# A change to a kernel

A Trainium2 kernel in Tile for eight cores. Each change is traced through the code before it is run; then its result is given, and at the end why.

## The inputs

From the reference program:

~~~python
kernel_name = 'mk_xattn_ffn_d1_seqx_r4_647808'
~~~

The reference program's inputs, by name, type and shape, before any split over the cores:

~~~text
x: bfloat16 [64, 128, 256]
ctx_1024: bfloat16 [64, 128, 256]
L0_xattn_igate_w: bfloat16 [8, 768]
L0_xattn_igate_b: bfloat16 [8]
L0_xattn_fgate_w: bfloat16 [8, 768]
L0_xattn_fgate_b: bfloat16 [8]
L0_xattn_ln_scale: bfloat16 [256]
L0_ffn_w1: bfloat16 [1024, 256]
L0_ffn_conv_w: bfloat16 [1024, 1, 3]
L0_ffn_conv_b: bfloat16 [1024]
L0_ffn_w2: bfloat16 [256, 1024]
~~~

## The kernel

This version passes the check below.

~~~python
import math
import ml_dtypes
import numpy as np
from concourse import bass, mybir
from concourse.libnrt import PhysicalAddress
from concourse.replica_groups import get_dma_mask_from_physical, logical_to_physical_core_id
AX = ("core_a", "core_b", "hbm")
BF = mybir.dt.bfloat16
F32 = mybir.dt.float32
F16 = mybir.dt.float16
I16 = mybir.dt.int16
ALU = mybir.AluOpType
ACT = mybir.ActivationFunctionType
AXL = mybir.AxisListType
ET = mybir.EngineType
NB = 8
GB = 4
FB = 2
NP = NB // FB
NH = 8
DH = 32
D = 256
HID = 1024
MAGIC = 1536.0
def input_shard_spec():
    return {"x": (AX, None, None), "ctx_1024": (AX, None, None)}
def _merge(*gens):
    todo = []
    for order, chunks in enumerate(gens):
        for i, c in enumerate(chunks):
            todo.append(((i + 0.5) / len(chunks), order, c))
    for _, _, c in sorted(todo, key=lambda t: (t[0], t[1])):
        c()
def kernel(tc, ins, outs):
    nc = tc.nc
    V, S, G, T = nc.vector, nc.scalar, nc.gpsimd, nc.tensor
    x, ctx, out = ins["x"], ins["ctx_1024"], outs[0]
    bf = ml_dtypes.bfloat16
    r = np.arange(128)
    head = np.array([4 * (n % 2) + 2 * (n // 4) + (n // 2) % 2 for n in range(NH)])
    maskh = (r[:, None] % 8 == head[None, :]).astype(np.float32)
    negm = np.where(r[:, None] <= r[None, :], 0.0, -1e30)
    cls = (r // 8) % 4
    sel = np.stack([cls == 3, cls < 2, (cls == 2) * 1.0 - (cls == 3) * 1.0, cls == 1, (cls > 1) * -1.0, (cls == 0) * 1.0 - (cls == 1) * 1.0], 1)
    c_all = nc.inline_tensor(np.concatenate([
        np.concatenate([np.eye(128), maskh, negm], 1).astype(bf),
        np.concatenate([np.eye(128), sel], 1).astype(np.float32).view(bf),
        np.eye(128).astype(np.float16).view(bf)], 1))
    cpool = tc.tile_pool(name="const", bufs=1)
    wpool = tc.tile_pool(name="work", bufs=2)
    ppool = tc.tile_pool(name="psum", bufs=2, space=bass.MemoryType.PSUM)
    dpool = tc.tile_pool(name="dram", bufs=1, space=bass.MemoryType.DRAM)
    with cpool as cp, wpool as wp, ppool as pp, dpool as dp:
        def aux(shape, dt, name):
            return pp.tile(shape, dt, name=name, tag="aux", bufs=2)
        cst = cp.tile([128, 660], BF, name="cst")
        idb, mskh, neg = cst[:, 0:128], cst[:, 128:136], cst[:, 136:264]
        cft = cst[:, 264:532].bitcast(F32)
        idh = cst[:, 532:660].bitcast(F16)
        idf = cft[:, 0:128]
        alp, bet, gam, alp2, bet2, gam2 = (cft[:, 128 + i:129 + i] for i in range(6))
        xa = [cp.tile([128, n, D], BF, name=f"xa{i}") for i, n in enumerate((FB, FB, 2 * FB))]
        ca = [cp.tile([128, n, D], BF, name=f"ca{i}") for i, n in enumerate((FB, FB, 2 * FB))]
        xs = [xa[0][:], xa[1][:], xa[2][:, 0:FB], xa[2][:, FB:2 * FB]]
        cx = [ca[0][:], ca[1][:], ca[2][:, 0:FB], ca[2][:, FB:2 * FB]]
        xr = x[:, :, :].rearrange("b p d -> p b d")
        cr = ctx[:, :, :].rearrange("b p d -> p b d")
        wgr = cp.tile([64, 768], BF, name="wgr")
        gbr = cp.tile([128, 2], BF, name="gbr")
        w1s = cp.tile([128, 8, D], BF, name="w1s")
        w2s = cp.tile([128, 2, HID], BF, name="w2s")
        cbb = cp.tile([128, 8], BF, name="cbb")
        lnb = cp.tile([128, D], BF, name="lnb")
        cwd = dp.tile([3, HID], BF, name="cwd")
        cwb = cp.tile([128, 3, HID], BF, name="cwb")
        ld = nc.sync.dma_start
        def load(i, lo, hi):
            ld(out=xa[i][:], in_=xr[:, lo:hi])
            ld(out=ca[i][:], in_=cr[:, lo:hi])
        load(0, 0, FB)
        ld(out=cst[:], in_=c_all[:, :])
        for i, nm in enumerate(("igate", "fgate")):
            src = ins[f"L0_xattn_{nm}_w"][:, :].unsqueeze(0).to_broadcast([4, 8, 768])
            ld(out=wgr[32 * i:32 * i + 32, :], in_=src)
        load(1, FB, 2 * FB)
        for i, nm in enumerate(("igate", "fgate")):
            src = ins[f"L0_xattn_{nm}_b"][:].rearrange("(o n u) -> o n u", o=1, u=1).to_broadcast([16, 8, 1])
            ld(out=gbr[:, i:i + 1], in_=src)
        ld(out=w1s[:], in_=ins["L0_ffn_w1"][:, :].rearrange("(m p) d -> p m d", p=128))
        ld(out=cwd[:], in_=ins["L0_ffn_conv_w"][:, :, :].rearrange("h o j -> (o j) h"))
        load(2, 2 * FB, 4 * FB)
        ld(out=lnb[:], in_=ins["L0_xattn_ln_scale"][:].rearrange("(o n) -> o n", o=1).to_broadcast([128, D]))
        ld(out=cwb[:].rearrange("p j h -> p (j h)"), in_=cwd[:].rearrange("j h -> (j h)").rearrange("(o n) -> o n", o=1).to_broadcast([128, 3 * HID]))
        ld(out=cbb[:], in_=ins["L0_ffn_conv_b"][:].rearrange("(m p) -> p m", p=128))
        ld(out=w2s[:], in_=ins["L0_ffn_w2"][:, :].rearrange("(m p) d -> p m d", p=128))
        S.preload_act_table_set("natural_log_exp_and_others")
        ones = cp.tile([128, 128], BF, name="ones")
        G.memset(ones[:], 1.0)
        onesf = cp.tile([128, 128], F32, name="onesf")
        G.memset(onesf[:], 1.0)
        mhalf = cp.tile([128, 2], F32, name="mhalf")
        G.memset(mhalf[:], -0.5)
        lnc = cp.tile([128, 1], F32, name="lnc")
        G.memset(lnc[:], 0.5 * math.log(DH))
        epsc = cp.tile([128, 1], F32, name="epsc")
        G.memset(epsc[:], 1e-5)
        mag = cp.tile([128, 1], F32, name="mag")
        G.memset(mag[:], -MAGIC)
        vaug = [cp.tile([128, FB, NH, DH + 2], BF, name=f"vaug{g}") for g in range(NP)]
        for t in vaug:
            G.memset(t[:, :, :, DH:DH + 1], 1.0)
            G.memset(t[:, :, :, DH + 1:DH + 2], -1.0)
        xqTs = [cp.tile([128, 2, FB, 130], BF, name=f"xqT{g}") for g in range(2)]
        for t in xqTs:
            G.memset(t[:, :, :, 0:1], 0.0)
            G.memset(t[:, :, :, 129:130], 0.0)
        cbf = cp.tile([128, 8], F32, name="cbf")
        wg = cp.tile([128, 6, 64], BF, name="wg")
        gbf = cp.tile([128, 2], F32, name="gbf")
        def gate_weights():
            pw = aux([128, 6, 64], BF, "pw")
            for k in range(6):
                T.transpose(pw[:, k], wgr[:, k * 128:(k + 1) * 128], idb[0:64, 0:64])
            S.copy(wg[:], pw[:])
        qT = [cp.tile([128, FB, 2, 128], BF, name=f"qT{g}") for g in range(NP)]
        kT = [cp.tile([128, FB, 2, 128], BF, name=f"kT{g}") for g in range(NP)]
        lnq = {}
        def ln1(g):
            h = {}
            def ctxt():
                pt = pp.tile([128, FB, 2, 128], BF, name="pt", tag="mm")
                for f in range(FB):
                    for k in range(2):
                        T.transpose(pt[:, f, k], cx[g][:, f, k * 128:(k + 1) * 128], idb)
                S.copy(kT[g][:], pt[:])
            def stats():
                mv = wp.tile([128, FB, 2], F32, name="mv1")
                st = wp.tile([128, FB, 6], F32, name="st1")
                for f in range(FB):
                    V.bn_stats(st[:, f], xs[g][:, f])
                for f in range(FB):
                    V.bn_aggr(mv[:, f], st[:, f])
                rs = wp.tile([128, FB], F32, name="rs1")
                if g < 2:
                    S.activation(rs[:], mv[:, :, 1], ACT.Ln, bias=epsc[:])
                    S.activation(rs[:], rs[:], ACT.Exp, scale=-0.5)
                else:
                    G.tensor_scalar(rs[:], mv[:, :, 1], 1e-5, 0.0, op0=ALU.add, op1=ALU.add)
                    G.tensor_tensor(rs[:], rs[:], mhalf[:], op=ALU.pow)
                h["mv"], h["rs"] = mv, rs
            def apply():
                q = wp.tile([128, FB, D], BF, name="q")
                for f in range(FB):
                    V.tensor_scalar(q[:, f], xs[g][:, f], h["mv"][:, f, 0:1], h["rs"][:, f:f + 1], op0=ALU.subtract, op1=ALU.mult)
                h["q"] = q
            def trans():
                q = h["q"]
                pt = pp.tile([128, FB, 2, 128], BF, name="pt", tag="mm")
                for f in range(FB):
                    for k in range(2):
                        T.transpose(pt[:, f, k], q[:, f, k * 128:(k + 1) * 128], idb)
                S.copy(qT[g][:], pt[:])
            def va():
                G.tensor_copy(vaug[g][:, :, :, 0:DH], cx[g].rearrange("p f (h e) -> p f h e", h=NH))
            return [ctxt, stats, apply, trans, va]
        Dm = [cp.tile([128, 2, 2, FB, 256], BF, name=f"Dm{g}") for g in range(NP)]
        en = [cp.tile([128, GB, NH], F32, name=f"en{g}") for g in range(2)]
        def gates(g):
            h = {}
            def c0():
                if g == 0:
                    V.tensor_copy(gbf[:], gbr[:])
                pz = aux([128, 2, 128], F32, "pz")
                for ty in (1, 0):
                    for k in range(6):
                        for bb in range(GB):
                            T.matmul(pz[32 * bb:32 * bb + 32, ty], lhsT=wg[:, k, 32 * ty:32 * ty + 32], rhs=(qT if k < 2 else kT)[g * 2 + bb // FB][:, bb % FB, k % 2], start=(k == 0), stop=(k == 5))
                ab = wp.tile([128, 128], F32, name="ab")
                S.activation(ab[:], pz[:, 1], ACT.Abs, bias=gbf[:, 1:2])
                S.activation(ab[:], ab[:], ACT.Exp, scale=-1.0)
                S.activation(ab[:], ab[:], ACT.Ln, bias=1.0)
                z0 = wp.tile([128, 128], F32, name="z0")
                V.tensor_scalar(z0[:], pz[:, 1], gbf[:, 1:2], 0.0, op0=ALU.add, op1=ALU.min)
                h.update(pz=pz, ab=ab, z0=z0)
            def c0b():
                pz, ab, z0 = h["pz"], h["ab"], h["z0"]
                cs = wp.tile([128, 128], F32, name="cs")
                V.tensor_tensor_scan(cs[:], z0[:], ab[:], 0.0, op0=ALU.add, op1=ALU.subtract)
                a = wp.tile([128, 128], F32, name="a")
                V.scalar_tensor_tensor(a[:], pz[:, 0], gbf[:, 0:1], cs[:], op0=ALU.add, op1=ALU.subtract)
                h.update(cs=cs, a=a)
            def c1():
                cs, a = h["cs"], h["a"]
                Mt = wp.tile([128, 128], F32, name="Mt")
                V.tensor_tensor_scan(Mt[:], a[:], a[:], -3.0e38, op0=ALU.max, op1=ALU.max)
                at = wp.tile([128, 128], F32, name="at")
                S.activation(at[:], a[:], ACT.Identity, scale=alp2, bias=bet2)
                mt = wp.tile([128, 128], F32, name="mt")
                S.activation(mt[:], Mt[:], ACT.Identity, scale=alp, bias=bet)
                Mh = wp.tile([128, 128], BF, name="Mh")
                V.tensor_copy(Mh[:], Mt[:])
                ah = wp.tile([128, 128], BF, name="ah")
                V.tensor_copy(ah[:], a[:])
                Rb = wp.tile([128, 1, 128], BF, name="Rb")
                V.scalar_tensor_tensor(Rb[:, 0], Mh[:], gam, mt[:], op0=ALU.mult, op1=ALU.add)
                Rms = []
                for hf in range(2):
                    Rm = wp.tile([128, NH // 2, 128], BF, name=f"Rm{hf}")
                    V.tensor_tensor(Rm[:], Rb[:].to_broadcast([128, 4, 128]), mskh[:, 4 * hf:4 * hf + 4].unsqueeze(2).to_broadcast([128, 4, 128]), op=ALU.mult)
                    Rms.append(Rm)
                Lb = wp.tile([128, 128], BF, name="Lb")
                V.scalar_tensor_tensor(Lb[:], ah[:], gam2, at[:], op0=ALU.mult, op1=ALU.add)
                V.tensor_tensor(cs[:], cs[:], Mt[:], op=ALU.add)
                h.update(Rm=Rms, Lb=Lb)
            def c3():
                pm = aux([128, GB, NH], F32, "pm")
                T.matmul(pm[:], lhsT=h["cs"][:], rhs=idf.rearrange("p (b c h) -> p b c h", b=GB, c=4)[:, :, 0], start=True, stop=True)
                S.activation(en[g][:], pm[:], ACT.Exp, scale=-1.0, bias=lnc[:])
                G.tensor_scalar(en[g][:], en[g][:], 1e-6 * math.sqrt(DH), 0.0, op0=ALU.add, op1=ALU.add)
            def dm(u, hf):
                def run():
                    for f in range(FB):
                        pd = pp.tile([128, 512], F32, name="pd", tag="mm")
                        p0 = 32 * (2 * u + f)
                        T.matmul(pd[:], lhsT=idb, rhs=neg.unsqueeze(1).to_broadcast([128, 4, 128]), start=True, stop=False)
                        T.matmul(pd[:], lhsT=h["Lb"][p0:p0 + 32], rhs=h["Rm"][hf][p0:p0 + 32], start=False, stop=True)
                        S.activation(Dm[g * 2 + u][:, hf, :, f], pd[:].rearrange("p (i s) -> p i s", i=2), ACT.Exp)
                return run
            return [c0, c0b, c1, dm(0, 0), dm(0, 1), c3, dm(1, 0), dm(1, 1)]
        mw, wts = {}, {}
        W1 = cp.tile([128, 2, 3, HID], BF, name="W1")
        W2 = cp.tile([128, 8, D], BF, name="W2")
        def wmean(nm, w, u):
            def run():
                if u == 0:
                    mw[nm] = cp.tile([128, 2], F32, name=f"sa{nm}")
                junk = wp.tile([128, 1024], BF, name="junk", bufs=1)
                S.activation(junk[:], w[:].rearrange("p m d -> p (m d)")[:, 1024 * u:1024 * u + 1024], ACT.Abs, accum_out=mw[nm][:, u:u + 1])
            return run
        def wscale(nm):
            def run():
                sa = mw[nm]
                ps = aux([128, 1], F32, "ps")
                for u in range(2):
                    T.matmul(ps[:], lhsT=onesf[:], rhs=sa[:, u:u + 1], start=(u == 0), stop=(u == 1))
                m_ = cp.tile([128, 1], F32, name=f"mw{nm}")
                V.tensor_scalar(m_[:], ps[:], 1.0 / (HID * D), 1e-5, op0=ALU.mult, op1=ALU.max)
                mr = cp.tile([128, 1], F32, name=f"mr{nm}")
                V.reciprocal(mr[:], m_[:])
                mw[nm] = (m_, mr)
            return run
        def wtern(nm, w):
            def run():
                wt = cp.tile([128, 2048], F16, name=f"wt{nm}")
                V.tensor_scalar(wt[:], w[:].rearrange("p m d -> p (m d)"), mw[nm][1][:], MAGIC, op0=ALU.mult, op1=ALU.add)
                V.tensor_scalar(wt[:], wt[:], MAGIC - 1.0, MAGIC + 1.0, op0=ALU.max, op1=ALU.min)
                wts[nm] = wt
            return run
        w1T = cp.tile([128, 2, HID], BF, name="w1T")
        def w1trans(k):
            def run():
                wt = wts["1"][:].rearrange("p (m d) -> p m d", m=8)
                pt = pp.tile([128, 8, 128], F16, name="ptw", tag="mm")
                for m in range(8):
                    T.transpose(pt[:, m], wt[:, m, k * 128:(k + 1) * 128], idh)
                S.activation(w1T[:, k], pt[:].rearrange("p m h -> p (m h)"), ACT.Identity, bias=mag[:])
            return run
        def w1fold(k, j):
            def run():
                eng = G if j == 2 else V
                eng.tensor_tensor(W1[:, k, j], w1T[:, k], cwb[:, j], op=ALU.mult)
            return run
        def w2trans(half):
            def run():
                wt = wts["2"][:].rearrange("p (m d) -> p m d", m=2)
                pt = pp.tile([128, 4, 2, 128], F16, name="ptv", tag="mm")
                for kk in range(4):
                    k = half * 4 + kk
                    for m in range(2):
                        T.transpose(pt[:, kk, m], wt[:, m, k * 128:(k + 1) * 128], idh)
                S.activation(W2[:, half * 4:(half + 1) * 4], pt[:].rearrange("p k m d -> p k (m d)"), ACT.Identity, bias=mag[:])
            return run
        ys = [cp.tile([128, FB, D], BF, name=f"ys{g}") for g in range(NP)]
        x2s, mxs = {}, {}
        def attn(g, fast=False):
            h = {}
            def qkm(hf):
                def run():
                    pq = pp.tile([128, 2, FB, 2, 128], F32, name="pq", tag="qk")
                    for f in range(FB):
                        for j in range(2):
                            for i2 in range(2):
                                p0 = 32 * (2 * hf + i2)
                                T.matmul(pq[:, i2, f, j], lhsT=kT[g][p0:p0 + 32, f, j], rhs=qT[g][p0:p0 + 32, f, j], start=True, stop=True)
                    h[hf] = pq
                return run
            def cm(hf):
                def run():
                    if hf == 0:
                        h["C"] = wp.tile([128, 2, 2, FB, 256], BF, name="C")
                    V.tensor_tensor(h["C"][:, hf].rearrange("p i f s -> p i (f s)"), h[hf][:].rearrange("p i f j s -> p i (f j s)"), Dm[g][:, hf].rearrange("p i f s -> p i (f s)"), op=ALU.mult)
                return run
            def num(f):
                def run():
                    pn = aux([128, NH, DH + 2], F32, "pn")
                    for n in range(NH):
                        i, j = n % 4, n // 4
                        T.matmul(pn[:, n], lhsT=h["C"][:, i // 2, i % 2, f, j * 128:(j + 1) * 128], rhs=vaug[g][:, f, n], start=True, stop=True)
                    h["pn", f] = pn
                return run
            def norm():
                b = g * FB
                eps = 1e-6 * math.sqrt(DH)
                den = wp.tile([128, FB, NH, 1], F32, name="den")
                hS = wp.tile([128, FB, NH, DH], F32, name="hS")
                h["hS"] = hS
                for sg in range(2):
                    for f in range(FB):
                        other = en[b // GB][:, b % GB + f] if sg == 0 else den[:, f, :, 0]
                        V.scalar_tensor_tensor(den[:, f, :, 0], h["pn", f][:, :, DH + sg], eps, other, op0=ALU.add, op1=ALU.max)
                V.reciprocal(den[:], den[:])
                if fast:
                    for f in range(FB):
                        V.tensor_tensor(hS[:, f], h["pn", f][:, :, 0:DH], den[:, f].to_broadcast([128, NH, DH]), op=ALU.mult)
                    return
                sh = wp.tile([128, 2, FB], F32, name="sh")
                h["sh"] = sh
                junk = wp.tile([128, D], BF, name="junk2")
                for f in range(FB):
                    V.tensor_tensor_reduce(hS[:, f], h["pn", f][:, :, 0:DH], den[:, f].to_broadcast([128, NH, DH]), 1.0, 0.0, ALU.mult, ALU.add, sh[:, 0, f:f + 1])
                    S.activation(junk[:], hS[:, f].rearrange("p h e -> p (h e)"), ACT.Square, accum_out=sh[:, 1, f:f + 1])
            def stat():
                h["r"], h["nmr"] = moments(h["sh"], True)
            def apply():
                t = wp.tile([128, FB, D], F32, name="t1")
                for f in range(FB):
                    S.activation(t[:, f], h["hS"][:, f].rearrange("p h e -> p (h e)"), ACT.Identity, scale=h["r"][:, f:f + 1], bias=h["nmr"][:, f:f + 1])
                    G.tensor_tensor(t[:, f], t[:, f], lnb[:], op=ALU.mult)
                h["t"] = t
            def resid():
                x2 = wp.tile([128, FB, D], F32, name="x2", bufs=4)
                mx = wp.tile([128, 2, FB], F32, name="mx")
                junk = wp.tile([128, D], BF, name="junk2")
                for f in range(FB):
                    V.tensor_tensor_reduce(x2[:, f], h["t"][:, f], xs[g][:, f], 1.0, 0.0, ALU.add, ALU.add, mx[:, 0, f:f + 1])
                    S.activation(junk[:], x2[:, f], ACT.Square, accum_out=mx[:, 1, f:f + 1])
                x2s[g], mxs[g] = x2, mx
            def fstat():
                h["mv"], h["r"] = bn_moments([h["hS"][:, f].rearrange("p h e -> p (h e)") for f in range(FB)])
            def fapply():
                t = wp.tile([128, FB, D], F32, name="t1")
                for f in range(FB):
                    V.scalar_tensor_tensor(t[:, f], h["hS"][:, f].rearrange("p h e -> p (h e)"), h["mv"][:, f, 0:1], lnb[:], op0=ALU.subtract, op1=ALU.mult)
                h["t"] = t
            def fresid():
                x2 = wp.tile([128, FB, D], F32, name="x2", bufs=4)
                for f in range(FB):
                    V.scalar_tensor_tensor(x2[:, f], h["t"][:, f], h["r"][:, f:f + 1], xs[g][:, f], op0=ALU.mult, op1=ALU.add)
                x2s[g] = x2
            head = [qkm(0), cm(0), qkm(1), cm(1), num(0), num(1), norm]
            return head + ([fstat, fapply, fresid] if fast else [stat, apply, resid])
        def bn_moments(rows):
            mv = wp.tile([128, FB, 2], F32, name="mv2")
            rr = wp.tile([128, FB], F32, name="rr2")
            st = wp.tile([128, FB, 6], F32, name="st2")
            for f in range(FB):
                V.bn_stats(st[:, f], rows[f])
            for f in range(FB):
                V.bn_aggr(mv[:, f], st[:, f])
            S.activation(rr[:], mv[:, :, 1], ACT.Ln, bias=epsc[:])
            S.activation(rr[:], rr[:], ACT.Exp, scale=-0.5)
            return mv, rr
        def moments(s, full):
            nm = wp.tile([128, FB], F32, name="nm_")
            v = wp.tile([128, FB], F32, name="v_")
            q = wp.tile([128, FB], F32, name="q_")
            V.tensor_scalar(nm[:], s[:, 0], -1.0 / D, 0.0, op0=ALU.mult, op1=ALU.add)
            V.tensor_scalar(v[:], s[:, 1], 1.0 / D, 1e-5, op0=ALU.mult, op1=ALU.add)
            V.tensor_tensor(q[:], nm[:], nm[:], op=ALU.mult)
            V.tensor_tensor(v[:], v[:], q[:], op=ALU.subtract)
            rr = wp.tile([128, FB], F32, name="r_")
            G.tensor_tensor(rr[:], v[:], mhalf[:], op=ALU.pow)
            if full:
                V.tensor_tensor(nm[:], nm[:], rr[:], op=ALU.mult)
            return rr, nm
        def quant(g, fast=False):
            h = {}
            def c0():
                c = wp.tile([128, FB, D], F32, name="c")
                h["am"] = wp.tile([128, FB], F32, name="amx")
                if fast:
                    mv, h["r"] = bn_moments([x2s[g][:, f] for f in range(FB)])
                    for f in range(FB):
                        V.tensor_scalar(c[:, f], x2s[g][:, f], mv[:, f, 0:1], None, op0=ALU.subtract)
                else:
                    h["r"], nm = moments(mxs[g], False)
                    for f in range(FB):
                        S.activation(c[:, f], x2s[g][:, f], ACT.Identity, bias=nm[:, f:f + 1])
                V.tensor_reduce(h["am"][:], c[:], axis=AXL.X, op=ALU.max, apply_absolute_value=True)
                h["c"] = c
            def c1():
                rr = h["r"]
                d = wp.tile([128, 3, FB], F32, name="d_")
                V.tensor_tensor(d[:, 0], h["am"][:], rr[:], op=ALU.mult)
                V.tensor_scalar(d[:, 0], d[:, 0], 1e-5, 1.0 / 127.0, op0=ALU.max, op1=ALU.mult)
                V.reciprocal(d[:, 1], d[:, 0])
                V.tensor_tensor(d[:, 1], d[:, 1], rr[:], op=ALU.mult)
                V.tensor_scalar(d[:, 2], d[:, 0], mw["1"][0][:], None, op0=ALU.mult)
                h["d"] = d
            def c2():
                d = h["d"]
                ch = wp.tile([128, FB, D], F16, name="ch")
                xq = wp.tile([128, FB, D], BF, name="xq")
                for f in range(FB):
                    V.tensor_scalar(ch[:, f], h["c"][:, f], d[:, 1, f:f + 1], MAGIC, op0=ALU.mult, op1=ALU.add)
                    (V if fast else G).tensor_scalar(xq[:, f], ch[:, f], -MAGIC, d[:, 2, f:f + 1], op0=ALU.add, op1=ALU.mult)
                h["xq"] = xq
            def c3():
                pt = aux([128, 2, FB, 128], BF, "ptq")
                for f in range(FB):
                    for k in range(2):
                        T.transpose(pt[:, k, f], h["xq"][:, f, k * 128:(k + 1) * 128], idb)
                S.copy(xqTs[g % 2][:, :, :, 1:129], pt[:])
            return [c0, c1, c2, c3]
        hss, bufd = {}, {}
        def ffn1(g, fs=(0, 1)):
            lo, hi = fs[0], fs[-1] + 1
            n = (hi - lo) * 128
            def tile(m):
                def run():
                    if m == 0 and lo == 0:
                        hss[g] = wp.tile([128, 8, FB * 128], BF, name="hs")
                    ph = pp.tile([128, n], F32, name="ph", tag="mm")
                    i = 0
                    for j in range(3):
                        for k in range(2):
                            T.matmul(ph[:], lhsT=W1[:, k, j, m * 128:(m + 1) * 128], rhs=xqTs[g % 2][:, k, lo:hi, j:j + 128], start=(i == 0), stop=(i == 5))
                            i += 1
                    S.activation(hss[g][:, m, lo * 128:hi * 128], ph[:], ACT.Silu, bias=cbf[:, m:m + 1])
                return run
            return [tile(m) for m in range(8)]
        def ffn2(g, fs=(0, 1)):
            h = {}
            lo, nf = fs[0], len(fs)
            n = nf * 128
            tail = nf == 1
            def buf(name, k, dt, bufs):
                if lo == 0:
                    bufd[name] = wp.tile([128, k, FB * 128], dt, name=name, bufs=bufs)
                return bufd[name][:, :, lo * 128:lo * 128 + n]
            def c0():
                hs = hss[g][:, :, lo * 128:lo * 128 + n]
                ha = buf("ha", 8, I16, 1)
                for u in range(2):
                    V.tensor_scalar(ha[:, 4 * u:4 * u + 4], hs[:, 4 * u:4 * u + 4].bitcast(I16), 0x7FFF, None, op0=ALU.bitwise_and)
                h["hb"] = ha.bitcast(BF)
            def c1():
                hb = h["hb"]
                f1 = buf("f1", 4, BF, 1)
                V.tensor_tensor(f1, hb[:, 0:4], hb[:, 4:8], op=ALU.max)
                V.tensor_tensor(f1[:, 0:2], f1[:, 0:2], f1[:, 2:4], op=ALU.max)
                f3 = wp.tile([128, nf, 128], BF, name=f"f3{n}")
                V.tensor_tensor(f3[:].rearrange("p f t -> p (f t)"), f1[:, 0], f1[:, 1], op=ALU.max)
                pf = aux([128, nf, 128], BF, "pf")
                for f in range(nf):
                    T.transpose(pf[:, f], f3[:, f], idb)
                h["pf"] = pf
            def c2():
                am = wp.tile([128, nf], F32, name=f"am2{n}")
                V.tensor_reduce(am[:], h["pf"][:], axis=AXL.X, op=ALU.max)
                V.tensor_scalar(am[:], am[:], 1e-5, 1.0 / 127.0, op0=ALU.max, op1=ALU.mult)
                sb = wp.tile([128, nf, 1], BF, name=f"sb{n}")
                with nc.allow_low_precision(reason="bf16 quantisation scale, the same one dequantises"):
                    V.reciprocal(sb[:, :, 0], am[:])
                dg = wp.tile([128, nf, 128], BF, name=f"dg{n}")
                (V if tail else G).tensor_tensor(dg[:], idb.unsqueeze(1).to_broadcast([128, nf, 128]), sb[:].to_broadcast([128, nf, 128]), op=ALU.mult)
                iv = wp.tile([128, nf], F32, name=f"iv{n}")
                V.reciprocal(iv[:], sb[:, :, 0])
                V.tensor_scalar(iv[:], iv[:], mw["2"][0][:], None, op0=ALU.mult)
                pb = aux([128, n], F32, "pb")
                T.matmul(pb[:], lhsT=ones[:], rhs=dg[:].rearrange("p f t -> p (f t)"), start=True, stop=True)
                sbc = wp.tile([128, 1, n], BF, name=f"sbc{n}")
                S.copy(sbc[:, 0], pb[:])
                h.update(iv=iv, sbc=sbc)
            def c3():
                hi = buf("hi", 8, I16, 1)
                hq = buf("hq", 8, BF, 2)
                for u in range(2):
                    sl = slice(4 * u, 4 * u + 4)
                    V.tensor_tensor(hi[:, sl], hss[g][:, sl, lo * 128:lo * 128 + n], h["sbc"][:].to_broadcast([128, 4, n]), op=ALU.mult)
                    if tail:
                        V.tensor_copy(hq[:, sl], hi[:, sl])
                    elif u == 0:
                        G.tensor_copy(hq[:, sl], hi[:, sl])
                    else:
                        S.copy(hq[:, sl], hi[:, sl])
                h["hq"] = hq
            def mm2(f):
                def run():
                    py = aux([128, D], F32, "py")
                    for k in range(8):
                        kk = k if tail else (k + 4) % 8
                        T.matmul(py[:], lhsT=h["hq"][:, kk, f * 128:(f + 1) * 128], rhs=W2[:, kk], start=(k == 0), stop=(k == 7))
                    if tail:
                        V.scalar_tensor_tensor(ys[g][:, lo + f], py[:], h["iv"][:, f:f + 1], x2s[g][:, lo + f], op0=ALU.mult, op1=ALU.add)
                    else:
                        yt = wp.tile([128, D], F32, name="yt")
                        S.activation(yt[:], py[:], ACT.Copy, scale=h["iv"][:, f:f + 1])
                        G.tensor_tensor(ys[g][:, f], yt[:], x2s[g][:, f], op=ALU.add)
                    if f == nf - 1:
                        b0 = g * FB + lo
                        nc.sync.dma_start(out=out[b0:b0 + nf].rearrange("b p d -> p b d"), in_=ys[g][:, lo:lo + nf])
                return run
            return [c0, c1, c2, c3] + [mm2(f) for f in range(nf)]
        pieces = [(0, 0, 2), (1, 0, 2), (2, 0, 2), (3, 0, 1), (3, 1, 2)]
        every = [cp.tile([128, 8, hi - lo, D], BF, name=f"every{g}{lo}") for g, lo, hi in pieces]
        with tc.collective(replica_groups=[list(range(8))], shared_outs=[e[:] for e in every], sems=len(pieces)) as cc:
            def gather(i):
                def run():
                    g, lo, hi = pieces[i]
                    for arm in tc.SwitchCoreId([ET.Pool, ET.SP], n=128):
                        rank = arm.logical % 8
                        root = logical_to_physical_core_id(arm.logical - rank, arm.node_id_4)
                        if rank == 0:
                            if i == 0:
                                cc.wait_entry_barrier(synchronizes=[e[:] for e in every])
                            n = sum(bin(get_dma_mask_from_physical(logical_to_physical_core_id(arm.logical + s, arm.node_id_4), root)).count("1") for s in range(1, 8))
                            cc.wait_inc(cc.sems[i], n, acquire=[every[i][:]])
                            for s in range(1, 8):
                                b0 = s * NB + g * FB
                                nc.sync.dma_start(out=out[b0 + lo:b0 + hi].rearrange("b p d -> p b d"), in_=every[i][:, s])
                        else:
                            pa = PhysicalAddress.from_phys(root, node_id=arm.node_id_4)
                            mask = get_dma_mask_from_physical(arm.pa.phys, root)
                            cc.remote_dma(every[i][:, rank], ys[g][:, lo:hi], remote_sem=cc.sems[i], pid=pa.pnc, routing_id=pa.rid, dma_engine_mask=mask)
                return run
            L, G0, G1 = [ln1(g) for g in range(NP)], gates(0), gates(1)
            A0, Q0 = attn(0, True), quant(0, True)
            w1f = [w1fold(k, j) for j in range(3) for k in range(2)]
            with tc.manual_schedule():
                for c in (L[0][0], gate_weights, L[0][1], L[0][2], L[1][0], L[0][3], L[1][1], L[1][2], L[1][3], L[0][4], L[1][4],
                          G0[0], wmean("1", w1s, 0), G0[1], G0[2], L[2][0], L[3][0], L[2][1], L[3][1],
                          G0[3], A0[0], G0[4], A0[2], wmean("1", w1s, 1), G0[5], A0[1], A0[3], L[2][2], L[3][2], wscale("1"),
                          L[2][3], L[3][3], A0[4], A0[5], wtern("1", w1s), A0[6], w1trans(0), w1trans(1), A0[7], G1[0],
                          A0[8], L[2][4], w1f[4], G1[1], A0[9], G1[2], Q0[0], w1f[0], Q0[1], w1f[1], Q0[2], w1f[5], L[3][4], Q0[3],
                          w1f[2], w1f[3], G0[6], G0[7], G1[3], G1[4], G1[5], G1[6], G1[7]):
                    c()
                V.tensor_copy(cbf[:], cbb[:])
            _merge([wmean("2", w2s, 0), wmean("2", w2s, 1), wscale("2"), wtern("2", w2s), w2trans(0), w2trans(1)], attn(1))
            _merge(ffn1(0), quant(1), attn(2))
            _merge(ffn1(1), ffn2(0) + [gather(0)], quant(2), attn(3))
            _merge(ffn1(2), ffn2(1) + [gather(1)], quant(3))
            _merge(ffn1(3, (0,)) + ffn1(3, (1,)), ffn2(2) + [gather(2)])
            _merge(ffn2(3, (0,)) + [gather(3)])
            _merge(ffn2(3, (1,)) + [gather(4)])
~~~

## The check

Each version is built for the chip and then run in the instruction-level simulator with its race detector on. The run must end, and the outputs must be finite and agree with the reference within bounds. A version can fail by a data race, a semaphore race, a deadlock, NaN or inf, wrong values, a read of memory that it has not written, or a refusal by the build. The simulator fills memory that was never written with NaN and refuses most reads of bytes that still belong to an earlier tile. Tile gives a tile its slot at its first write; tiles of one tag take their slots in the order in which the code first writes them, while other ready work may be reordered; a deadlock over slots is found when the kernel is built. The race detector takes semaphore waits and drains, with what follows from them, as order. Queue order serves between TensorE's matmuls and transposes, except in the row-tile case below; on another engine it does not order a compute instruction's write after an earlier compute instruction's read, whatever the distance. It also counts as data races, when nothing orders them, two engines on one PSUM bank and 32-partition quadrant, reads included; two matmuls from different row tiles of one tiling mode into one bank and quadrant; and two Pool instructions in which different Q7 cores both read or both write the same 16 partitions, the cores being counted from each operand's start partition. A wait on an engine's compute instruction covers its earlier compute instructions. Most reads of SBUF or PSUM bytes last written under another tensor's name are refused, padding included.

## Change 1, to the kernel above

~~~diff
--- before.py
+++ after.py
@@ -219,11 +219,13 @@
                 G.tensor_scalar(en[g][:], en[g][:], 1e-6 * math.sqrt(DH), 0.0, op0=ALU.add, op1=ALU.add)
             def dm(u, hf):
                 def run():
-                    for f in range(FB):
-                        pd = pp.tile([128, 512], F32, name="pd", tag="mm")
+                    pds = [pp.tile([128, 512], F32, name="pd", tag="mm") for _ in range(FB)]
+                    for pd in pds:
+                        T.matmul(pd[:], lhsT=idb, rhs=neg.unsqueeze(1).to_broadcast([128, 4, 128]), start=True, stop=False)
+                    for f, pd in enumerate(pds):
                         p0 = 32 * (2 * u + f)
-                        T.matmul(pd[:], lhsT=idb, rhs=neg.unsqueeze(1).to_broadcast([128, 4, 128]), start=True, stop=False)
                         T.matmul(pd[:], lhsT=h["Lb"][p0:p0 + 32], rhs=h["Rm"][hf][p0:p0 + 32], start=False, stop=True)
+                    for f, pd in enumerate(pds):
                         S.activation(Dm[g * 2 + u][:, hf, :, f], pd[:].rearrange("p (i s) -> p i s", i=2), ACT.Exp)
                 return run
             return [c0, c0b, c1, dm(0, 0), dm(0, 1), c3, dm(1, 0), dm(1, 1)]
@@ -540,10 +542,10 @@
             with tc.manual_schedule():
                 for c in (L[0][0], gate_weights, L[0][1], L[0][2], L[1][0], L[0][3], L[1][1], L[1][2], L[1][3], L[0][4], L[1][4],
                           G0[0], wmean("1", w1s, 0), G0[1], G0[2], L[2][0], L[3][0], L[2][1], L[3][1],
-                          G0[3], A0[0], G0[4], A0[2], wmean("1", w1s, 1), G0[5], A0[1], A0[3], L[2][2], L[3][2], wscale("1"),
-                          L[2][3], L[3][3], A0[4], A0[5], wtern("1", w1s), A0[6], w1trans(0), w1trans(1), A0[7], G1[0],
-                          A0[8], L[2][4], w1f[4], G1[1], A0[9], G1[2], Q0[0], w1f[0], Q0[1], w1f[1], Q0[2], w1f[5], L[3][4], Q0[3],
-                          w1f[2], w1f[3], G0[6], G0[7], G1[3], G1[4], G1[5], G1[6], G1[7]):
+                          G0[3], A0[0], G0[4], A0[2], wmean("1", w1s, 1), G0[5], A0[1], L[2][2], L[3][2], A0[3], L[2][3], L[3][3], wscale("1"),
+                          A0[4], A0[5], wtern("1", w1s), A0[6], G1[0], w1trans(0), w1trans(1), A0[7], G1[1], G0[6],
+                          A0[8], L[2][4], w1f[4], G1[2], A0[9], G0[7], Q0[0], w1f[0], G1[3], Q0[1], w1f[1], G1[4], Q0[2], w1f[5], L[3][4], G1[5], Q0[3],
+                          w1f[2], w1f[3], G1[6], G1[7]):
                     c()
                 V.tensor_copy(cbf[:], cbb[:])
             _merge([wmean("2", w2s, 0), wmean("2", w2s, 1), wscale("2"), wtern("2", w2s), w2trans(0), w2trans(1)], attn(1))
~~~

### Trace

1. Hunk by hunk:
- Hunk 1, `dm(u, hf)`: two `pd` tiles (tag "mm", PSUM, 2 slots) are now made together. The order becomes mask matmul into both, `Lb`/`Rm` matmul into both, then both `Exp` into `Dm[g*2+u][:, hf, :, f]`. Shapes and `p0` are unchanged.
- Hunk 2, manual list: `A0[3]` goes behind `L[2][2]`, `L[3][2]`; `wscale("1")` behind `L[3][3]`; `G1[0]` right behind `A0[6]`; `G1[1]`, `G0[6]` ahead of `A0[8]`; `G1[2]` ahead of `A0[9]`; `G0[7]`, `G1[3]`, `G1[4]`, `G1[5]` in among the Q0 pieces. Tags touched: "mm", "aux", "qk", and the work tags of gates, ln1, attn and quant.

2. Is the reordered list complete, and does each closure find its dictionary entries? The changed stretch, in full: A0[1], L2[2], L3[2], A0[3], L2[3], L3[3], wscale, A0[4], A0[5], wtern, A0[6], G1[0], w1trans(0), w1trans(1), A0[7], G1[1], G0[6], A0[8], L2[4], w1f4, G1[2], A0[9], G0[7], Q0[0], w1f0, G1[3], Q0[1], w1f1, G1[4], Q0[2], w1f5, L3[4], G1[5], Q0[3], w1f2, w1f3, G1[6], G1[7]. All A0 0..9, G0 6..7, G1 0..7, Q0 0..3 and the six folds appear once. Each family stays in ascending order where one piece feeds the next: `wscale` precedes `wtern`, which precedes `w1trans`, which precedes every fold. Nothing is missing.

3. PSUM space and the slots of "mm". `pd` is 512 F32 = 2048 bytes, one bank. "mm" takes 2 banks, "aux" 2, and `pq` is 2·2·2·128·4 = 4096 bytes, so "qk" takes 2·2 = 4. The total is 8 and no tile grew.

4. Can holding both "mm" slots at once deadlock? First trip, G0[3]: pd f=0 takes one slot and f=1 the other. The "mm" tiles before it are the `pt` of L2[0] and L3[0], each emptied by `S.copy(kT[g][:], pt[:])` inside the piece that wrote it. G0[4] then needs both slots, and G0[3]'s two `Exp` readers stand earlier in the list. ACT runs those without needing anything from G0[4]. Middle trip, G0[6]: the previous holders are `ptw` of w1trans(0) and (1), each read by its own `S.activation(w1T[:, k], ...)`, which is already issued. Last trip, G1[7]: the holders are G1[6]'s pair, read by G1[6]'s own `Exp`s. No "mm" tile has a reader in a later piece, so each wait points backwards in the list and no cycle forms.

5. Does splitting the accumulation into two interleaved groups lose a partial sum? The TensorE order is neg→pd0 (`start=True`), neg→pd1 (`start=True`), Lb→pd0, Lb→pd1 (`start=False`). The Trainium skill's PSUM page says a first matmul clears written-bits over its own 2 KiB bank and quadrants only, and two such groups collide only inside one bank. pd0 and pd1 are both live, so they hold different banks. The second start therefore leaves pd0's bits set, and Lb→pd0 adds as intended.

6. Row tiles: the `Lb` matmuls use K=32 at p0 = 32·(2u+f). For u=0 that is 0 and 32; for u=1 it is 64 and 96. They now stand side by side on TensorE and may overlap in the array. Do they share a bank? One writes pd0 and the other pd1, so no. The mask matmul uses all 128 rows, another tiling mode than the 32-row one, so it is not one of two row tiles of one mode. When a slot is reused, for instance G0[4] after G0[3], or G0[7] after G0[6], the `Exp` read of the old tile lies between and Tile orders the new write behind it. ACT reading pd0 while Lb runs into pd1 touches a different bank.

7. Slots of "aux" in the new order: pw, pz (G0[0]), pm (G0[5]), ps (wscale), pn f=0 (A0[4]), pn f=1 (A0[5]), pz (G1[0]), pm (G1[5]), ptq (Q0[3]). The riskiest is `G1[0]` moved up: pz needs a slot while both pn tiles hold theirs. Who still reads pn? `norm` is A0[6], with `V.scalar_tensor_tensor(den..., h["pn", f]...)` and the `fast` branch `V.tensor_tensor(hS[:, f], h["pn", f]...)`. It stands directly before G1[0]. `fstat` and `fapply` read `hS` and `fresid` reads `t`, not pn. Had G1[0] come before A0[6], the wait would have pointed forwards; as written it points backwards. pz is last read in c0b, G1[1], and pm and ptq come later. No cycle.

8. "qk": pq of A0[0] and A0[2], read by A0[1] and A0[3]. A0[3] is only delayed past L2[2], L3[2], which touch no "qk" tile. The next user is attn(1), after the list.

9. Data needed by the moved G1[0]: it reads `wg`, `qT[2]`, `qT[3]`, `kT[2]`, `kT[3]`. L2[0] and L3[0] write kT, L2[3] and L3[3] write qT, and all stand earlier. `gbf` was written by `G0[0]`, since the cast sits under `if g == 0`.

10. Work tags with 2 buffers: `ab`, `z0`, `cs`, `a`, `Mt`, `at`, `mt`, `Mh`, `ah`, `Rb`, `Rm0`, `Rm1`, `Lb` are each made twice, once per gates call. G0's `Lb` and `Rm` keep their own slot although G1[2] now runs between G0[6] and G0[7]. `q`: L2[2], L3[2] reuse the slots of L0 and L1, whose transposes are long issued; their readers L2[3], L3[3] follow. `mv2`, `rr2`, `st2` go A0[7], then Q0[0], and A0[9] reads A0's `r` from the first of the two slots. `hS`, `t1`, `c` are in unchanged order.

11. Consumers of the moved results. `Dm[0]` is complete after G0[3], G0[4], before A0[1] and A0[3]. `Dm[1]` is filled by G0[6], G0[7] before attn(1), and `Dm[2]`, `Dm[3]` by G1[3], G1[4], G1[6], G1[7] before attn(2) and attn(3). `en[0]` comes from G0[5], before `norm`; `en[1]` from G1[5], before attn(2). The exponent argument and destination of `Dm` are unchanged, with `f` paired by `enumerate(pds)` both for `p0` and for the write.

12. Pool: L2[4], w1f4, w1f5, L3[4] and c3's `G.tensor_scalar(en[g]...)` only change places. All their operands start at partition 0, so each Q7 core keeps its own 16 partitions. Their sources (`ca`, `w1T`, `cwb`, `en`) have tracked writers, and no operand moved to a new engine, so no legality rule is newly met.

13. Weighing: no fault emerges on any traced schedule. The riskiest new access is the pair of simultaneous `pd` accumulation groups, closed by each tile owning a full bank and by the readers of earlier "mm" tiles standing in their own pieces. Next is pz of G1[0] taking a pn slot, closed by A0[6] just before it. Values stay the same, so the version is expected to pass.

Verdict before the run: it passes the check (chance of passing: 93 in 100).

### Result

The version passed the check.

## Why change 1 passed

A near version deadlocked:

~~~text
concourse.bass_interp.DeadlockException: Deadlock detected!
Tile pz_462 (needed by I-463, InstMatmult from kernel.py::177) is waiting for a slot of tag 'aux' of pool 'psum' (bufs=2); all of that tag's slots are held by pn_441, pn_450.
Tile pq_787 (needed by I-788, InstMatmult from kernel.py::296) is waiting for a slot of tag 'qk' of pool 'psum' (bufs=2); all of that tag's slots are held by pq_678, pq_694.
If the tiles on a line above must be live at the same time, raise bufs= for their tag or give some of them another tag.
Core 0, ins I-464, InstMatmult from kernel.py::177 deadlocked waiting for instruction I-463, InstMatmult from kernel.py::177 to start in instruction I-464
[cut]
~~~

From that version to this one:

~~~diff
--- before.py
+++ after.py
@@ -544,5 +544,5 @@
                           G0[0], wmean("1", w1s, 0), G0[1], G0[2], L[2][0], L[3][0], L[2][1], L[3][1],
                           G0[3], A0[0], G0[4], A0[2], wmean("1", w1s, 1), G0[5], A0[1], L[2][2], L[3][2], A0[3], L[2][3], L[3][3], wscale("1"),
-                          A0[4], A0[5], wtern("1", w1s), G1[0], A0[6], w1trans(0), w1trans(1), A0[7], G1[1], G0[6],
+                          A0[4], A0[5], wtern("1", w1s), A0[6], G1[0], w1trans(0), w1trans(1), A0[7], G1[1], G0[6],
                           A0[8], L[2][4], w1f[4], G1[2], A0[9], G0[7], Q0[0], w1f[0], G1[3], Q0[1], w1f[1], G1[4], Q0[2], w1f[5], L[3][4], G1[5], Q0[3],
                           w1f[2], w1f[3], G1[6], G1[7]):
~~~

The place most likely to break is `G1[0]`, whose `pz = aux([128, 2, 128], F32, "pz")` needs one of the two "aux" slots. `A0[4]` and `A0[5]` have just filled both with `pn`. Those tiles are freed only after their last reader, `norm` (`A0[6]`), through `V.scalar_tensor_tensor(den[:, f, :, 0], h["pn", f]...)` and the fast branch's `V.tensor_tensor(hS[:, f], h["pn", f]...)`. The list prints `A0[6], G1[0]`, so the wait for a slot points backwards. `pz` is last read in `G1[1]`, before `pm` of `G1[5]` and `ptq` of `Q0[3]` ask for slots.

The near version differs only in printing `G1[0], A0[6]`. Its message says that `pz_462` waits for a slot of 'aux' (bufs=2) held by `pn_441, pn_450`. The matmuls into `pz` then wait for `norm`, which the manual list puts behind them. VectorE's own order likely closes the circle: `c0`'s `z0` instruction reads `pz` and stands before `norm`. The `pq_787` line is likely a consequence.

The rule, from the message and the code: under `tc.manual_schedule()`, a tile's wait for a slot must not depend on a reader listed later that itself waits, through its engine's own order or its data, for that tile or for work behind it. The paired `pd` tiles pass because every earlier "mm" tile is read inside its own piece, and two live tiles hold different banks.

On a chip. No chip run of this version is shown, and a pass in the simulator leaves that open.

The trace in hindsight. The forecast was right, and for the right cause. Step 7 decided it: it listed the "aux" users, named `G1[0]` as the riskiest move, and said that before `A0[6]` the wait "would have pointed forwards". The near run shows exactly that. Recounted: 2 "mm" banks, 2 "aux" and 2·2 for "qk" make 8; `p0` is 0, 32, 64, 96; both dm readers stand in their own pieces. One slip, in step 1: "`G0[7]`, `G1[3]`, `G1[4]`, `G1[5]` in among the Q0 pieces"; `G0[7]` stands before `Q0[0]`, behind `A0[9]`, and only the other three lie among them. Step 13 ranked the `pd` pair above `pz`, whereas the near run failed on `pz`. The pass settles the interleaved `pd` groups for the simulator.

To carry over. When pieces of a manually ordered list are moved, list the users of each small PSUM tag in the new order and check that the last reader of every tile holding a slot stands before the next tile that needs that slot.
